# A change to a kernel

A Trainium2 kernel in raw Bass. Each change is traced through the code before it is run; then its result is given, and at the end why.

## The inputs

From the reference program:

~~~python
kernel_name = 'mk_gnn_preln_d1_gnn_r64_586c95'
~~~

The reference program's inputs, by name, type and shape:

~~~text
x: float32 [100000, 160]
src: int32 [25000]
dst: int32 [25000]
edge_attr_3: float32 [25000, 3]
edge_attr_64: float32 [25000, 64]
L0_gnn_W_skip0: float32 [64, 96]
L0_gnn_W_skip1: float32 [32, 32]
L0_gnn_W_nl0: float32 [64, 64]
L0_gnn_W_nl1: float32 [32, 32]
L0_gnn_W_fc1: float32 [64, 64]
L0_gnn_W_fc2: float32 [64, 224]
L0_gnn_W_out_s: float32 [96, 96]
L0_gnn_W_out_v: float32 [128, 32]
~~~

## The kernel

This version passes the check below. Parts that the changes do not touch are left out, as marked.

~~~python
from contextlib import ExitStack
import concourse.bass as bass
from concourse import mybir
ALU = mybir.AluOpType
ACT = mybir.ActivationFunctionType
F32 = mybir.dt.float32
F16 = mybir.dt.float16
BF16 = mybir.dt.bfloat16
I32 = mybir.dt.int32
AX_X = mybir.AxisListType.X
P = 128
EPS = 1e-5
def gnn_layer(nc, x, src, dst, edge_vec, edge_feat_t, w_skip0, w_skip1, w_nl0, w_nl1,
              w_fc1, w_fc2, w_out_s, w_out_v, out):
    N, F = x.shape
    S = w_skip0.shape[0]
    V = w_skip1.shape[0]
    SG = w_skip0.shape[1]
    W = w_fc2.shape[1]
    Z = SG + 3 * V
    assert (S, V, F, SG, W) == (64, 32, 160, 96, 224)
    ET, NT = src.shape
# ... lines 23 to 29 stand in the diff
    LAST_P = (N - (NM - 1) * MN) // G
# ... lines 31 to 37 stand in the diff
    TS = 256
    messages = nc.dram_tensor("messages", (1 + ET * NT, MW), F32).ap()
    with ExitStack() as ctx:
        def sb(name, shape, dt=F32):
            return ctx.enter_context(nc.sbuf_tensor(name, shape, dt))
# ... lines 43 to 77 stand in the diff
        wnl_a = sb("wnl_a", [P, S + 2 * V])
        wnl_z = sb("wnl_z", [P, 4 * V])
        wfc1 = sb("wfc1", [2 * EF, 2 * EF])
        wfc2 = sb("wfc2", [2 * EF, W])
# ... lines 82 to 94 stand in the diff
        zeros_w = sb("zeros_w", [ET, P])
        row0 = sb("row0", [1, MW])
        U = 4
# ... lines 98 to 130 left out
        macro_base = sb("macro_base", [ET, 1])
        iota_key = sb("iota_key", [ET, MN])
# ... lines 133 to 140 stand in the diff
        ob = sb("ob", [P, U, G, F])
        s_in = sem("s_in")
        s_pad = sem("s_pad")
        s_w = sem("s_w")
        s_clr = sem("s_clr")
        s_const = sem("s_const")
        s_gp_steps = sem("s_gp_steps")
        s_dve_steps = sem("s_dve_steps")
        s_tab = sem("s_tab")
# ... lines 150 to 152 left out
        s_held = sem("s_held")
        b_hot = sem("b_hot")
        b_pre = sem("b_pre")
# ... lines 156 to 162 stand in the diff
        b_rows_sb = sem("b_rows_sb")
        b_most = sem("b_most")
        b_fin = sem("b_fin")
# ... lines 166 to 193 left out
        class Nodes:
            def __init__(self, name):
# ... lines 196 to 202 left out
                self.norm = sem(f"{name}_norm")
                self.norm_d = sem(f"{name}_norm_d")
# ... lines 205 to 212 stand in the diff
                self.res = sem(f"{name}_res")
                self.st = [sem(f"{name}_st{u}") for u in range(U)]
# ... lines 215 to 238 left out
        def wait(eng, s, value):
            if not (isinstance(value, int) and value <= 0):
                eng.wait_ge(s, value)
        def earlier(q, b, depth, per):
            return q // depth * per if isinstance(q, int) else (q - b) * (per // depth)
# ... lines 244 to 250 stand in the diff
            round_b(NT // BR - 1)
        def tile_exists(t):
            return not isinstance(t, int) or 0 <= t < NT
        def groups(eng, body):
# ... lines 255 to 268 left out
        def macros(eng, body):
# ... lines 270 to 275 left out
            for i in range(U + U * full, NM):
                body(i, i % U)
        def macro_exists(i):
            return not isinstance(i, int) or 0 <= i < NM
        with ExitStack() as psum_ctx:
            def ps(name, shape, dt=F32):
# ... lines 282 to 289 stand in the diff
            p_w = bank[1][0:ET, :].rearrange("p (t c) -> p t c", c=TS)[:, :, 0:W]
            p_x = bank[2][0:ET, :].rearrange("p (t c) -> p t c", c=TS)[:, :, 0:F]
            p_xs = p_x[:, :, 0:S]
            p_xv = p_x[:, :, S:F].rearrange("p t (i k) -> p t i k", i=3)
            p_m = bank[3][0:ET, 0:2 * (V + Z)].rearrange("p (t c) -> p t c", c=V + Z)
# ... lines 295 to 297 left out
            q_z = [bank[2 + h][:, :].rearrange("p (t c) -> p t c", c=TS) for h in range(2)]
            block = psum_ctx.enter_context(nc.Block())
            @block.sync
            def _(sp):
                sp.dma_start(src_i[:], src).then_inc(s_in, 16)
                sp.dma_start(vec[:], edge_vec).then_inc(s_in, 16)
                sp.wait_ge(s_pad, 1)
                sp.dma_start(dst_i[0:ET, :], dst).then_inc(s_in, 16)
                sp.wait_ge(s_clr, 1)
# ... lines 307 to 364 left out
                sp.wait_ge(b_fin, 1)
# ... lines 366 to 368 left out
            def _(pool):
                pool.memset(dst_i[:], 0).then_inc(s_pad, 1)
                pool.memset(neg_half[:], -0.5).then_inc(s_const, 1)
                pool.memset(ident[:], 0.0).then_inc(s_gp_steps, 1)
# ... lines 373 to 379 stand in the diff
                pool.affine_select(out=tri_before[:], in_=tri_before[:], compare_op=ALU.is_ge, fill=1.0, base=0,
                                   pattern=[[-1, ET]], channel_multiplier=1).then_inc(s_const, 1)
                pool.affine_select(out=tri_rest[:], in_=tri_rest[:], compare_op=ALU.is_gt, fill=1.0, base=0,
                                   pattern=[[1, ET]], channel_multiplier=-1).then_inc(s_const, 1)
                def gathers(q, b):
                    wait(pool, e_norm, q - D + 1)
                    pool.wait_ge(e_idx, q + 1)
                    pool.sem_inc(s_held, 1)
                    for t in range(GE):
                        pool.indirect_dma_start(xg[:, b, t, :], None, x[:, :],
                                                bass.IndirectOffsetOnAxis(ap=dst_g[:, b, t:t + 1], axis=0)
                                                ).then_inc(e_x[b], 16)
                def scales(q, b):
                    pool.wait_ge(e_var, q + 1)
# ... lines 394 to 408 stand in the diff
                    if within(q + 3):
                        gathers(q + 3, (b + 3) % D)
                    if within(q + 2):
                        scales(q + 2, (b + 2) % D)
                    if within(q - 1):
# ... lines 414 to 419 left out
                        pool.tensor_tensor(cr_a[:, :, 2, :], w4xv[:, :, 0, :],
                                           h[:, :, 1:2].to_broadcast((ET, GE, V)), ALU.mult).then_inc(e_gp, 1)
# ... lines 422 to 450 left out
                pool.wait_ge(b_fin, 1)
# ... lines 452 to 455 left out
                pool.wait_ge(b_fin, 1)
                with pool.If(pool.value_load(most_i[0:1, 0:1]) > CAP):
                    pool.iota(iota_i[:], pattern=[[1, 4], [G, P]], base=0, channel_multiplier=0).then_inc(r_iota, 1)
                    nodes(redo, True)
            @block.vector
            def _(dve):
                steps = [0]
                def link(ins):
                    steps[0] += 1
                    ins.then_inc(s_dve_steps, 1)
                    dve.wait_ge(s_dve_steps, steps[0])
                for t in (wfc1, wo_v, wo_u, wsk_a, wsk_z, wnl_a, wnl_z, row0, zeros_w):
# ... lines 468 to 498 stand in the diff
                    last.then_inc(chain, 1)
                    dve.wait_ge(chain, base + 1)
                    dve.tensor_tensor(sums[:, 0, :], stat[:, :, 1], stat[:, :, 4], ALU.subtract)
                    dve.tensor_tensor(sums[:, 1, :], stat[:, :, 2], stat[:, :, 5], ALU.add)
                    dve.tensor_tensor(sums[:, 2, :], stat[:, :, 1], stat[:, :, 4], ALU.add).then_inc(chain, 1)
                    if meanwhile[0]:
                        meanwhile[0]()
                    dve.wait_ge(chain, base + 2)
                    dve.tensor_tensor(sums[:, 3, :], sums[:, 0, :], sums[:, 0, :], ALU.mult)
                    dve.tensor_scalar(sums[:, 1, :], sums[:, 1, :], 1.0 / F, EPS, ALU.mult, ALU.add).then_inc(chain, 1)
                    if meanwhile[1]:
                        meanwhile[1]()
                    dve.wait_ge(chain, base + 3)
                    dve.scalar_tensor_tensor(out=sums[:, 4, :], in0=sums[:, 3, :], scalar=0.25,
                                             in1=sums[:, 1, :], op0=ALU.mult, op1=ALU.add).then_inc(done, 1)
                def shift(bias, sums, rstd):
                    return dve.scalar_tensor_tensor(out=bias, in0=sums[:, 2, :], scalar=-0.5, in1=rstd,
                                                    op0=ALU.mult, op1=ALU.mult)
                def shift_e(q, b):
                    dve.wait_ge(e_pw, q + 1)
                    shift(e_bias[:, b, :], e_sum[:, b, :, :], e_rstd[:, b, :]).then_inc(e_ln, 1)
                def stats_e(q, b):
# ... lines 521 to 553 stand in the diff
                    h = hat[:, bass.ds(p * GE, GE), :]
                    dve.wait_ge(e_wsb, p + 1)
# ... lines 556 to 559 left out
                    dve.tensor_tensor(w4xv[:], w[:, :, W - V:W].unsqueeze(2).to_broadcast((ET, GE, 3, V)),
                                      p_xv, ALU.mult).then_inc(e_w4xv, 1)
                    dve.tensor_tensor(xvh[:], h3.to_broadcast((ET, GE, 3, V)), p_xv, ALU.mult).then_inc(e_dot, 1)
# ... lines 563 to 566 left out
                    dve.tensor_tensor(parts[:, :, :, 0:V],
                                      w[:, :, 2 * S:2 * S + V].unsqueeze(2).to_broadcast((ET, GE, 3, V)),
                                      p_xv, ALU.mult).then_inc(e_px, 1)
                    dve.wait_ge(e_dot, 3 * p + 1)
                    dve.tensor_tensor(dot[:, 0, :, :], xvh[:, :, 0, :], xvh[:, :, 1, :], ALU.add).then_inc(e_dot, 1)
# ... lines 572 to 584 left out
                def complete(p, c):
# ... lines 586 to 593 left out
                    dve.tensor_copy(msg[:, c, :, LOCAL:NODE + 1], place_of[:, bass.ds(p * GE, GE), :]).then_inc(e_fix, 1)
# ... lines 595 to 607 left out
                def nodes(n, every, parts=(OPEN, ROUNDS)):
                    def stats_n(i, u, meanwhile=(None, None)):
                        dve.wait_ge(n.x[u], earlier(i, u, U, 16) + 16)
                        wait(dve, n.norm, 2 * (i - U) + 2)
# ... lines 612 to 625 stand in the diff
                            wait(dve, n.st[u], earlier(i, u, U, 16))
                        dve.wait_ge(n.sg, 2 * i + h + 1)
                        z = q_z[h]
                        o = ob[:, u, 4 * h:4 * h + 4, :]
                        dve.tensor_tensor(o[:, :, 0:S], z[:, :, 0:S], sg[:, h, :, 0:S], ALU.mult)
                        dve.tensor_tensor(o[:, :, S:F].rearrange("p t (i k) -> p t i k", i=3),
                                          z[:, :, SG:Z].rearrange("p t (i k) -> p t i k", i=3),
                                          sg[:, h, :, S:SG].unsqueeze(2).to_broadcast((P, 4, 3, V)),
                                          ALU.mult).then_inc(n.mul, 1)
                    def residual(i, u):
                        dve.wait_ge(n.mul, 2 * i + 2)
                        dve.tensor_tensor(ob[:, u, :, :], ob[:, u, :, :], xb[:, u, :, :], ALU.add).then_inc(n.res, 1)
                    def places(i):
                        def chunk(k, b):
                            c = i * NC + k
                            dve.wait_ge(r_m[b], (c + (2 if b == 0 else 1)) // 2 * 16 if isinstance(c, int)
# ... lines 642 to 656 left out
                    def norm_last(i, u):
                        wait(dve, n.t, 2 * (i - 2) + 2)
                        dve.wait_ge(n.ln, i + 1)
                        for g in (3, 7):
                            dve.tensor_scalar(nn[:, u % 2, g // 4, :, 3], xb[:, u, g, :], n_rstd[:, u, g:g + 1],
                                              n_bias[:, u, g:g + 1], ALU.mult, ALU.add).then_inc(n.norm_d, 1)
# ... lines 663 to 671 left out
                    def round_n(i, u):
# ... lines 673 to 676 left out
                            norm_last(i + 1, (u + 1) % U)
# ... lines 678 to 684 stand in the diff
                            stats_n(i + 2, (u + 2) % U, hots)
                        else:
                            for h in hots:
# ... lines 688 to 709 left out
                for j in range(2):
                    same, cross = slice(2 * V * j, 2 * V * j + V), slice(2 * V * j + V, 2 * V * j + 2 * V)
                    dve.tensor_scalar(wo_v[same, :], wo_v[same, :], 1.0 / 32.0, None, ALU.mult)
                    last = dve.tensor_scalar(wo_v[cross, :], wo_v[cross, :], 1.5 ** 0.5 / 32.0, None, ALU.mult)
# ... lines 714 to 716 left out
                dve.wait_ge(b_fin, 1)
# ... lines 718 to 725 left out
            def _(act):
                act.wait_ge(s_tab, 1)
                act.activation(vec_r[:], vec_d2[:], ACT.Sqrt).then_inc(s_sqrt, 1)
                def norm_e(q, b, tiles):
                    act.wait_ge(e_ln, q + 1)
                    wait(act, e_t, q - 1)
                    for t in tiles:
                        last = act.activation(hn[:, b % 2, :, t], xg[0:ET, b, t, :], ACT.Relu,
# ... lines 734 to 757 stand in the diff
                        p = q - 2
                        if within(p):
                            act.wait_ge(e_tt, GE * p + t + 1)
                            wait(act, e_m, GE * p + t - 1)
                            act.activation(tpt[:, t % 2, :], p_tt, ACT.Copy).then_inc(e_ttsb, 1)
                    def put(p, c, j):
                        if within(p):
                            act.wait_ge(e_m, GE * p + 2 * j + 2)
                            if j == 0:
                                wait(act, e_st[c], earlier(p, c, 2, 16))
                            act.activation(msg[:, c, 2 * j:2 * j + 2, :], p_m, ACT.Copy).then_inc(e_msb, 1)
                    if within(q):
# ... lines 770 to 772 left out
                        act.activation(hz[:, c, :], p_tz, ACT.Copy).then_inc(e_ht, 1)
# ... lines 774 to 787 left out
                    if within(q):
                        act.wait_ge(e_w, q + 1)
                        wait(act, e_tp, q - 1)
                        act.activation(w_sb[:, c, :, :], p_w, ACT.Copy).then_inc(e_wsb, 1)
                    if isinstance(q, int) and q == NG + 1:
                        nodes(main, False, (OPEN,))
                def nodes(n, every, parts=(OPEN, ROUNDS)):
                    def norm(i, u, h):
                        act.wait_ge(n.ln, i + 1)
                        wait(act, n.t, 2 * (i - 2) + h + 1)
                        for g in range(4 * h, 4 * h + 3):
                            last = act.activation(nn[:, u % 2, h, :, g % 4], xb[:, u, g, :], ACT.Relu,
                                                  bias=n_bias[:, u, g:g + 1], scale=n_rstd[:, u, g:g + 1])
                        last.then_inc(n.norm, 1)
                    def evacuate(i, h):
                        act.wait_ge(n.t, 2 * i + h + 1)
# ... lines 804 to 819 stand in the diff
                        act.activation(sg[:, h, :, :], q_z[h][:, :, 0:SG], ACT.Sigmoid).then_inc(n.sg, 1)
                    def rows_of(i, u):
                        wait(act, n.g[u], earlier(i, u, U, 64))
                        act.activation(slot_m[:, u, :], slots_i[:, bass.ds(i * BPM, BPM)], ACT.Copy).then_inc(n.idx, 1)
                    if OPEN in parts:
                        norm(0, 0, 0)
                        norm(0, 0, 1)
                        if not every:
                            act.wait_ge(b_fin, 1)
                            for i in range(U):
                                rows_of(i, i)
# ... lines 831 to 851 stand in the diff
                            rows_of(i + 4, u)
# ... lines 853 to 856 left out
                act.wait_ge(b_fin, 1)
                with act.If(act.value_load(most_i[0:1, 0:1]) > CAP):
                    nodes(redo, True)
# ... lines 860 to 897 stand in the diff
                pe.wait_ge(s_w, 16 * len(weight_loads))
                idt = ident[0:ET, 0:ET]
                TURN = (0, SG, SG + P)
# ... lines 901 to 908 left out
                def round_e(q, b):
                    p, c = q - 2, b % 2
                    def turn(t, p=p, c=c):
# ... lines 912 to 916 left out
                        for i in range(3):
                            last = pe.transpose(p_tt[:, i * ET:(i + 1) * ET], tp[:, c, t, TURN[i]:TURN[i] + P], idt)
                        last.then_inc(e_tt, 1)
                    def project(t):
# ... lines 921 to 928 left out
                        pe.matmul(p_m[:, t % 2, 0:SG], a[0:SG, 0:ET], wo_s[:], start=(t % 2 == 0), stop=True,
                                  skip_group_check=True)
                        pe.matmul(p_m[:, t % 2, SG:SG + 2 * V], a[:, ET:2 * ET], wo_v[:], start=False, stop=True,
                                  skip_group_check=True)
                        last = pe.matmul(p_m[:, t % 2, SG + 2 * V:Z + V], a[:, 2 * ET:3 * ET], wo_u[:],
                                         start=False, stop=True, skip_group_check=True)
                        last.then_inc(e_m, 1)
                    def weights(tiles):
# ... lines 937 to 941 left out
                        for t in tiles:
                            part = slice(EF * (t // 2), EF * (t // 2) + EF)
                            last = pe.matmul(p_w[:, t, :], hid[part, t % 2 * ET:(t % 2 + 1) * ET], wfc2[part, :],
# ... lines 945 to 963 left out
                    if within(q):
                        wait(pe, e_px, q)
                        for t in range(GE):
                            pe.matmul(p_x[:, t, 0:P], ht[:, c, t * ET:(t + 1) * ET], wnl_a[:],
                                      start=(t % 2 == 0), stop=True, skip_group_check=True)
                            if t % 2 == 1:
                                j = t // 2
                                last = pe.matmul(p_x[:, 2 * j:2 * j + 2, P:F], hz[:, c, :],
# ... lines 972 to 976 left out
                def nodes(n, every):
# ... lines 978 to 984 left out
                    def skip(i, h):
# ... lines 986 to 988 left out
                        for t in range(4):
                            pe.matmul(z[:, t, 0:F], nt_a[:, h, t * P:(t + 1) * P], wsk_a[:], start=(t % 2 == 0),
                                      stop=False, skip_group_check=True)
                            if t % 2 == 1:
                                j = t // 2
                                pe.matmul(z[:, 2 * j:2 * j + 2, F:Z], nt_z[:, h, :],
# ... lines 995 to 1008 stand in the diff
                            for t in range(RC):
                                pe.wait_ge(n.hot, (i * NC + k) * RC + t + 1)
                                for g in range(G):
                                    last = pe.matmul(q_z[g // 4][:, g % 4, 0:Z], key_hot[:, t % 2, g * P:g * P + P],
                                                     again[:, b, t, 0:Z], start=False, stop=True, skip_group_check=True)
                                last.then_inc(r_used, 1)
                        chunks(pe, chunk)
                        for h in range(2):
                            pe.matmul(q_z[h][:, 0, 0:Z], zeros_w[:], again[:, 0, 0, 0:Z], start=False, stop=True,
                                      skip_group_check=True).then_inc(n.z, 1)
# ... lines 1019 to 1070 left out
~~~

## The check

Each version is built for the chip and then run in the instruction-level simulator with its race detector on. The run must end, and the outputs must be finite and agree with the reference within bounds. A version can fail by a data race, a semaphore race, a deadlock, NaN or inf, wrong values, a read of memory that it has not written, or a refusal by the build. The simulator fills memory that was never written with NaN and refuses most reads of bytes that still belong to an earlier tile.

## Change 1, to the kernel above

~~~diff
--- before.py
+++ after.py
@@ -23,7 +23,7 @@
     GE = 4
     NG = NT // GE
     EF = w_fc1.shape[0]
-    assert NT % GE == 0 and NT % 8 == 0
+    assert NT % GE == 0
     G = 8
     MN = P * G
     NM = -(-N // MN)
@@ -31,7 +31,10 @@
     assert N % G == 0
     BPM = G // 2
     NB = NM * BPM
-    CAP = P
+    CAP = P // 2
+    BR, BLOCK, BATCH = 20, 10, 5
+    W_EVEN, W_ODD, SHARE, ROUND = 2.0 ** 4, 2.0 ** -12, 2.0 ** 16, 1.5 * 2.0 ** 23
+    assert NT % BR == 0 and BR == 2 * BLOCK and BLOCK * ET < 2048 and ET * NT < 2 ** 15
     MW = 200
     LOCAL, NODE = Z, Z + 1
     TU = SG + 6 * V
@@ -43,35 +46,47 @@
         def sem(name):
             return ctx.enter_context(nc.semaphore(name))
         ident = sb("ident", [P, P])
-        tri_before = sb("tri_before", [ET, ET], BF16)
-        tri_rest = sb("tri_rest", [ET, ET], BF16)
-        ones_bf = sb("ones_bf", [ET, ET], BF16)
+        tri_before = sb("tri_before", [ET, ET], F16)
+        tri_rest = sb("tri_rest", [ET, ET], F16)
+        ones_h = sb("ones_h", [ET, ET], F16)
         iota_i = sb("iota_i", [P, 512], I32)
         iota_bin = sb("iota_bin", [P, NB], F16)
-        iota_slot = sb("iota_slot", [P, CAP], F16)
-        iota_local = sb("iota_local", [P, 2 * P])
-        zeros_bf = sb("zeros_bf", [P, NB], BF16)
+        iota_slot = sb("iota_slot", [P, P], F16)
+        iota_local = sb("iota_local", [P, P])
+        zeros_h = sb("zeros_h", [P, NB], F16)
         neg_half = sb("neg_half", [P, G])
         ones = sb("ones", [P, 1])
         src_i = sb("src_i", [ET, NT], I32)
         dst_i = sb("dst_i", [P, NT], I32)
-        row_i = sb("row_i", [ET, 1], I32)
+        row_i = sb("row_i", [ET, BLOCK], I32)
         tmp_a = sb("tmp_a", [ET, NT], I32)
         tmp_b = sb("tmp_b", [ET, NT], I32)
+        tmp_c = sb("tmp_c", [ET, NT], I32)
         bin_of = sb("bin_of", [ET, NT])
         place_of = sb("place_of", [ET, NT, 2])
-        tile_no = sb("tile_no", [ET, NT])
-        neg_tile = sb("neg_tile", [ET, NT])
-        row_no = sb("row_no", [ET, 1])
+        odd = sb("odd", [ET, NT])
+        weight = sb("weight", [ET, NT])
+        first_slot = sb("first_slot", [ET, NT])
+        rounder = sb("rounder", [ET, BATCH])
+        unit = sb("unit", [ET, NT])
+        unit_odd = sb("unit_odd", [ET, NT])
+        sign = sb("sign", [ET, NT])
+        row_no = sb("row_no", [ET, BLOCK])
+        neg_row = sb("neg_row", [ET, BLOCK])
+        part_i = sb("part_i", [P, 1], I32)
+        unit_of_slot = sb("unit_of_slot", [P, 1])
         vec = sb("vec", [ET, NT, 3])
         vec_sq = sb("vec_sq", [ET, NT, 3])
         vec_d2 = sb("vec_d2", [ET, NT])
         vec_r = sb("vec_r", [ET, NT])
         vec_n = sb("vec_n", [ET, 2, NT])
         hat = sb("hat", [ET, NT, 4])
-        slots_i = sb("slots_i", [CAP, NB], I32)
-        tab_row = sb("tab_row", [CAP, NB])
-        most = sb("most", [ET, 1])
+        slots_i = sb("slots_i", [P, NB], I32)
+        tab_row = sb("tab_row", [P, 2, NB])
+        empty = sb("empty", [P, 2, NB])
+        whole = sb("whole", [ET, NB])
+        rest = sb("rest", [ET, NB])
+        most = sb("most", [ET, 4])
         most_i = sb("most_i", [ET, 1], I32)
         wsk_a = sb("wsk_a", [P, SG + 2 * V])
         wsk_z = sb("wsk_z", [P, 4 * V])
@@ -82,13 +97,15 @@
         wo_s = sb("wo_s", [S + V, SG])
         wo_v = sb("wo_v", [P, 2 * V])
         wo_u = sb("wo_u", [P, 2 * V])
-        BR = 8
-        bin_hot = sb("bin_hot", [ET, BR, NB], BF16)
+        bin_hot = sb("bin_hot", [ET, BR, NB], F16)
         rank_junk = sb("rank_junk", [ET, 2, NB], BF16)
         rank = sb("rank", [ET, BR])
-        off_slot = sb("off_slot", [ET, GE, CAP])
-        slot_t = sb("slot_t", [ET, GE, CAP], BF16)
-        slot_r = sb("slot_r", [ET, GE, CAP], BF16)
+        both = sb("both", [ET, 2, BATCH])
+        share = sb("share", [ET, 2, BATCH])
+        evens = sb("evens", [ET, 2, BATCH])
+        slot = sb("slot", [ET, BR])
+        off_slot = sb("off_slot", [ET, 2, P])
+        slot_v = sb("slot_v", [ET, BLOCK, P], F16)
         D = 4
         msg = sb("msg", [ET, 2, GE, Z + V])
         hu = sb("hu", [ET, GE, 3, V])
@@ -133,8 +150,7 @@
         key_hot = sb("key_hot", [ET, 2, MN])
         slot_m = sb("slot_m", [P, U, BPM], I32)
         mg = sb("mg", [P, U, BPM, MW])
-        hot = sb("hot", [P, 2, BPM, 2 * P])
-        off = sb("off", [P, 2 * P])
+        hot = sb("hot", [P, 2, BPM, P])
         nt_a = sb("nt_a", [P, 2, 4 * P])
         nt_z = sb("nt_z", [P, 2, P])
         sg = sb("sg", [P, 2, 4, SG])
@@ -156,7 +172,10 @@
         b_rank = sem("b_rank")
         b_off = sem("b_off")
         b_slot = sem("b_slot")
-        b_row = sem("b_row")
+        b_split = sem("b_split")
+        b_share = sem("b_share")
+        b_dec = sem("b_dec")
+        b_empty = sem("b_empty")
         b_const = sem("b_const")
         b_tab = sem("b_tab")
         b_end = sem("b_end")
@@ -205,8 +224,6 @@
                 self.t = sem(f"{name}_t")
                 self.ht = sem(f"{name}_ht")
                 self.hot = sem(f"{name}_hot")
-                self.off = sem(f"{name}_off")
-                self.hot_a = sem(f"{name}_hot_a")
                 self.z = sem(f"{name}_z")
                 self.sg = sem(f"{name}_sg")
                 self.mul = sem(f"{name}_mul")
@@ -244,7 +261,7 @@
         def edge_tiles(eng, body):
             def round_b(q):
                 for k in range(BR):
-                    body(q * BR + k, k)
+                    body(q * BR + k, k, q)
             round_b(0)
             with eng.Fori(1, NT // BR - 1) as q:
                 round_b(q)
@@ -282,8 +299,7 @@
                 return psum_ctx.enter_context(nc.psum_tensor(name, shape, dt))
             bank = [ps(f"bank{i}", [P, 1024]) for i in range(4)]
             p_cnt = [bank[0][0:ET, 512 * j:512 * j + NB] for j in range(2)]
-            p_tile = bank[1][:, 0:NB]
-            p_row = bank[2][:, 0:NB]
+            p_tab = [bank[1][:, 0:NB], bank[2][:, 0:NB]]
             p_t = bank[0][:, 0:GE * ET]
             p_h = p_t[:, 0:2 * ET]
             p_tz = bank[0][:, 512:512 + ET]
@@ -373,7 +389,8 @@
                 pool.memset(tri_before[:], 0.0).then_inc(s_gp_steps, 1)
                 pool.memset(tri_rest[:], 0.0).then_inc(s_gp_steps, 1)
                 pool.iota(iota_i[:], pattern=[[1, 512]], base=0, channel_multiplier=0).then_inc(s_const, 1)
-                pool.iota(row_i[:], pattern=[[1, 1]], base=1, channel_multiplier=1).then_inc(s_const, 1)
+                pool.iota(row_i[:], pattern=[[ET, BLOCK]], base=1, channel_multiplier=1).then_inc(s_const, 1)
+                pool.iota(part_i[:], pattern=[[0, 1]], base=0, channel_multiplier=1).then_inc(s_const, 1)
                 pool.wait_ge(s_gp_steps, 3)
                 pool.affine_select(out=ident[:], in_=ident[:], compare_op=ALU.not_equal, fill=1.0, base=0,
                                    pattern=[[-1, P]], channel_multiplier=1).then_inc(s_const, 1)
@@ -394,15 +411,31 @@
                     pool.tensor_tensor(e_rstd[:, b, :], e_sum[:, b, 4, :], neg_half[0:ET, 0:GE], ALU.pow).then_inc(e_pw, 1)
                 gathers(0, 0)
                 gathers(1, 1)
-                def tile_b(t, k):
-                    wait(pool, b_tab, t - GE + 1)
-                    pool.wait_ge(b_rank, t + 1)
-                    pool.sem_inc(s_held, 1)
-                    pool.tensor_scalar(slot_r[:, k % GE, :], iota_slot[0:ET, :], rank[:, k:k + 1], row_no[:, 0:1],
-                                       ALU.is_equal, ALU.mult).then_inc(b_row, 1)
+                def tile_b(t, k, q):
+                    if k % BATCH == BATCH - 1:
+                        n, b, first = BR // BATCH * q + k // BATCH, k // BATCH % 2, k - BATCH + 1
+                        tiles = bass.ds(t - BATCH + 1, BATCH)
+                        ranks = rank[:, first:k + 1]
+                        pool.wait_ge(b_rank, t + 1)
+                        wait(pool, b_slot, t - BR + 1)
+                        pool.tensor_tensor(both[:, b, :], ranks, unit[:, tiles], ALU.mult).then_inc(b_split, 1)
+                        pool.tensor_tensor(share[:, b, :], ranks, unit_odd[:, tiles], ALU.mult).then_inc(b_share, 1)
+                        pool.wait_ge(b_split, 4 * n + 1)
+                        pool.tensor_tensor(evens[:, b, :], both[:, b, :], rounder[:], ALU.add).then_inc(b_split, 1)
+                        pool.wait_ge(b_share, 2 * n + 1)
+                        pool.tensor_tensor(share[:, b, :], share[:, b, :], first_slot[:, tiles], ALU.add).then_inc(b_share, 1)
+                        pool.wait_ge(b_split, 4 * n + 2)
+                        pool.tensor_tensor(evens[:, b, :], evens[:, b, :], rounder[:], ALU.subtract).then_inc(b_split, 1)
+                        pool.wait_ge(b_split, 4 * n + 3)
+                        pool.tensor_tensor(evens[:, b, :], evens[:, b, :], sign[:, tiles], ALU.mult).then_inc(b_split, 1)
+                        pool.wait_ge(b_split, 4 * n + 4)
+                        pool.wait_ge(b_share, 2 * n + 2)
+                        pool.tensor_tensor(slot[:, first:k + 1], evens[:, b, :], share[:, b, :], ALU.add).then_inc(b_dec, 1)
+                    if isinstance(t, int) and t == BLOCK:
+                        scales(0, 0)
+                    if isinstance(t, int) and t == BR - 1:
+                        scales(1, 1)
                 pool.wait_ge(b_const, 1)
-                scales(0, 0)
-                scales(1, 1)
                 edge_tiles(pool, tile_b)
                 gathers(2, 2)
                 def round_e(q, b):
@@ -468,31 +501,27 @@
                     last = dve.memset(t[:], 0.0)
                 link(last)
                 link(dve.memset(row0[:, LOCAL:LOCAL + 1], -1.0))
-                dve.memset(ones_bf[:], 1.0)
+                dve.memset(ones_h[:], 1.0)
                 dve.memset(ones[:], 1.0)
-                dve.memset(zeros_bf[:], 0.0).then_inc(s_clr, 1)
+                dve.memset(zeros_h[:], 0.0).then_inc(s_clr, 1)
                 dve.wait_ge(s_in, 48)
                 def rows_of(q, b):
                     wait(dve, e_x[b], earlier(q, b, D, 64))
                     dve.tensor_copy(dst_g[:, b, :], dst_i[:, bass.ds(q * GE, GE)]).then_inc(e_idx, 1)
                 for q in range(D):
                     rows_of(q, q)
-                dve.wait_ge(s_const, 6)
-                link(dve.tensor_tensor(vec_sq[:], vec[:], vec[:], ALU.mult))
-                link(dve.tensor_tensor(vec_d2[:], vec_sq[:, :, 0], vec_sq[:, :, 1], ALU.add))
-                dve.tensor_tensor(vec_d2[:], vec_d2[:], vec_sq[:, :, 2], ALU.add).then_inc(s_tab, 1)
+                dve.wait_ge(s_const, 7)
                 dve.tensor_copy(iota_bin[:], iota_i[:, 0:NB])
-                dve.tensor_copy(iota_slot[:], iota_i[:, 0:CAP])
-                dve.tensor_copy(iota_local[:], iota_i[:, 0:2 * P])
-                link(dve.tensor_scalar(tmp_a[:], src_i[:], 10, 2, ALU.logical_shift_right, ALU.logical_shift_left))
-                link(dve.tensor_scalar(tmp_b[:], src_i[:], 1, BPM - 1, ALU.logical_shift_right, ALU.bitwise_and))
-                link(dve.tensor_tensor(bin_of[:], tmp_a[:], tmp_b[:], ALU.add))
-                link(dve.tensor_scalar(tmp_a[:], src_i[:], 3, P - 1, ALU.logical_shift_right, ALU.bitwise_and))
-                link(dve.tensor_scalar(tmp_b[:], src_i[:], 1, 7, ALU.bitwise_and, ALU.logical_shift_left))
-                link(dve.tensor_tensor(place_of[:, :, 0], tmp_a[:], tmp_b[:], ALU.add))
-                dve.tensor_copy(place_of[:, :, 1], src_i[:])
-                dve.tensor_copy(tile_no[:], iota_i[0:ET, 0:NT])
-                link(dve.tensor_copy(row_no[:], row_i[:]))
+                dve.tensor_copy(iota_slot[:], iota_i[:, 0:P])
+                dve.tensor_copy(iota_local[:], iota_i[:, 0:P])
+                dve.tensor_scalar(tmp_a[:], src_i[:], 10, 2, ALU.logical_shift_right, ALU.logical_shift_left)
+                dve.tensor_scalar(tmp_c[:], src_i[:], 1, None, ALU.bitwise_and)
+                link(dve.tensor_scalar(tmp_b[:], src_i[:], 1, 2, ALU.logical_shift_right, ALU.bitwise_and))
+                link(dve.tensor_tensor(tmp_a[:], tmp_a[:], tmp_b[:], ALU.add))
+                dve.tensor_tensor(bin_of[:], tmp_a[:], tmp_c[:], ALU.add)
+                link(dve.tensor_scalar(tmp_b[:], src_i[:], 1, 1, ALU.logical_shift_right, ALU.bitwise_and))
+                link(dve.tensor_copy(odd[:], tmp_b[:]))
+                link(dve.tensor_scalar(weight[:], odd[:], W_ODD - W_EVEN, W_EVEN, ALU.mult, ALU.add))
                 def layer_norm(rows, stat, sums, chain, base, done, meanwhile=(None, None)):
                     for t in range(rows.shape[1]):
                         last = dve.bn_stats(stat[:, t, :], rows[:, t, :])
@@ -521,33 +550,75 @@
                     dve.wait_ge(e_x[b], earlier(q, b, D, 64) + 64)
                     wait(dve, e_norm, q - D + 1)
                     layer_norm(xg[0:ET, b, :, :], e_stat[:, b, :, :], e_sum[:, b, :, :], e_sums, 3 * q, e_var)
-                dve.memset(most[:], 0.0)
-                dve.tensor_scalar(neg_tile[:], tile_no[:], -1.0, None, ALU.mult).then_inc(b_const, 1)
+                dve.memset(empty[:, 0, :], 0.0)
+                link(dve.memset(empty[:, 1, :], 0.5))
                 def bins_of(t, k):
                     wait(dve, b_tab, t - BR + 1)
-                    dve.tensor_scalar(bin_hot[:, k, :], iota_bin[0:ET, :], bin_of[:, bass.ds(t, 1)], None,
-                                      ALU.is_equal).then_inc(b_hot, 1)
+                    dve.tensor_scalar(bin_hot[:, k, :], iota_bin[0:ET, :], bin_of[:, bass.ds(t, 1)],
+                                      weight[:, bass.ds(t, 1)], ALU.is_equal, ALU.mult).then_inc(b_hot, 1)
                 for t in range(4):
                     bins_of(t, t)
-                stats_e(0, 0)
-                stats_e(1, 1)
-                shift_e(0, 0)
-                def tile_b(t, k):
+                dve.tensor_scalar(first_slot[:], odd[:], float(CAP), None, ALU.mult)
+                dve.memset(rounder[:], ROUND)
+                dve.tensor_scalar(unit[:], odd[:], 1.0 / W_ODD / W_EVEN - W_EVEN ** -2, W_EVEN ** -2, ALU.mult, ALU.add)
+                dve.tensor_scalar(unit_odd[:], odd[:], SHARE / W_ODD / W_EVEN, None, ALU.mult)
+                dve.tensor_scalar(sign[:], odd[:], -SHARE - 1.0, 1.0, ALU.mult, ALU.add)
+                dve.tensor_copy(row_no[:], row_i[:])
+                link(dve.tensor_copy(unit_of_slot[:], part_i[:]))
+                dve.tensor_scalar(neg_row[:], row_no[:], -1.0, None, ALU.mult).then_inc(b_const, 1)
+                link(dve.tensor_scalar(unit_of_slot[:], unit_of_slot[:], float(CAP), None, ALU.is_ge))
+                link(dve.tensor_scalar(unit_of_slot[:], unit_of_slot[:], 1.0 / W_ODD - 1.0 / W_EVEN, 1.0 / W_EVEN,
+                                       ALU.mult, ALU.add))
+                link(dve.tensor_tensor(vec_sq[:], vec[:], vec[:], ALU.mult))
+                link(dve.tensor_tensor(vec_d2[:], vec_sq[:, :, 0], vec_sq[:, :, 1], ALU.add))
+                dve.tensor_tensor(vec_d2[:], vec_d2[:], vec_sq[:, :, 2], ALU.add).then_inc(s_tab, 1)
+                link(dve.tensor_scalar(tmp_a[:], src_i[:], 3, P - 1, ALU.logical_shift_right, ALU.bitwise_and))
+                dve.tensor_copy(place_of[:, :, 0], tmp_a[:])
+                dve.tensor_copy(place_of[:, :, 1], src_i[:])
+                def tile_b(t, k, q):
+                    if k % BLOCK == 3 and not (isinstance(t, int) and t < BR):
+                        m = 2 * q + k // BLOCK - 2
+                        r = k // BLOCK % 2
+                        dve.wait_ge(b_tab, t - 13)
+                        dve.scalar_tensor_tensor(out=empty[:, r, :], in0=p_tab[r], scalar=0.0, in1=empty[:, r, :],
+                                                 op0=ALU.is_equal, op1=ALU.add).then_inc(b_empty, 1)
                     wait(dve, b_rank, t - 1)
+                    wait(dve, b_dec, BR // BATCH * q + k // BATCH + 1 - BR // BATCH)
                     dve.wait_ge(b_pre, t + 1)
                     dve.tensor_tensor_reduce(out=rank_junk[:, k % 2, :], in0=bin_hot[:, k, :], in1=p_cnt[k % 2], scale=1.0,
                                              scalar=0.0, op0=ALU.mult, op1=ALU.add,
                                              accum_out=rank[:, k:k + 1]).then_inc(b_rank, 1)
                     if tile_exists(t + 4):
                         bins_of(t + 4, (k + 4) % BR)
+                    if isinstance(t, int) and t == BATCH:
+                        stats_e(0, 0)
+                    if isinstance(t, int) and t == BLOCK + BATCH:
+                        stats_e(1, 1)
+                    if isinstance(t, int) and t == BR - 1:
+                        shift_e(0, 0)
                 edge_tiles(dve, tile_b)
                 dve.wait_ge(b_end, 1)
-                dve.reduce_max(most[:], p_cnt[(NT - 1) % 2], AX_X).then_inc(b_most, 1)
-                dve.wait_ge(b_most, 1)
-                dve.tensor_copy(most_i[:], most[:])
+                total = p_cnt[(NT - 1) % 2]
+                link(dve.tensor_scalar(whole[:], total, 1.0 / W_EVEN, ROUND, ALU.mult, ALU.add))
+                link(dve.tensor_scalar(whole[:], whole[:], ROUND, None, ALU.subtract))
+                dve.reduce_max(most[:, 0:1], whole[:], AX_X)
+                link(dve.scalar_tensor_tensor(out=rest[:], in0=total, scalar=1.0 / W_EVEN, in1=whole[:],
+                                              op0=ALU.mult, op1=ALU.subtract))
+                dve.reduce_max(most[:, 1:2], rest[:], AX_X)
+                for r in range(2):
+                    last = dve.scalar_tensor_tensor(out=empty[:, r, :], in0=p_tab[r], scalar=0.0, in1=empty[:, r, :],
+                                                    op0=ALU.is_gt, op1=ALU.mult)
+                link(last)
                 dve.wait_ge(b_rows_sb, 1)
-                dve.scalar_tensor_tensor(out=slots_i[:], in0=p_tile, scalar=float(ET), in1=tab_row[:],
-                                         op0=ALU.mult, op1=ALU.add).then_inc(b_fin, 1)
+                dve.tensor_scalar(most[:, 2:3], most[:, 1:2], SHARE, None, ALU.mult)
+                for r in range(2):
+                    last = dve.scalar_tensor_tensor(out=tab_row[:, r, :], in0=empty[:, r, :], scalar=2.0 * BLOCK * ET,
+                                                    in1=tab_row[:, r, :], op0=ALU.mult, op1=ALU.add)
+                link(last)
+                dve.tensor_tensor(most[:, 3:4], most[:, 0:1], most[:, 2:3], ALU.max)
+                link(dve.tensor_tensor(empty[:, 0, :], tab_row[:, 0, :], tab_row[:, 1, :], ALU.add))
+                dve.tensor_copy(most_i[:], most[:, 3:4])
+                dve.tensor_scalar(slots_i[:], empty[:, 0, :], float(ET * NT), None, ALU.min).then_inc(b_fin, 1)
                 def products(p, c):
                     w = w_sb[:, c, :, :]
                     h3 = hat[:, bass.ds(p * GE, GE), 0:3].unsqueeze(3)
@@ -612,14 +683,14 @@
                         wait(dve, n.norm_d, 2 * (i - U) + 2)
                         layer_norm(xb[:, u, :, :], n_stat[:, u, :, :], n_sum[:, u, :, :], n.c, 3 * i, n.var,
                                    meanwhile)
-                    def hot_n(i, u, bins=range(BPM - 1)):
+                    def hot_n(i, u, bins=range(BPM)):
                         if 0 in bins:
                             dve.wait_ge(n.g[u], earlier(i, u, U, 64) + 64)
                             wait(dve, n.z, 2 * (i - 2) + 2)
                         for k in bins:
                             last = dve.tensor_scalar(hot[:, u % 2, k, :], iota_local[:], mg[:, u, k, LOCAL:LOCAL + 1],
                                                      None, ALU.is_equal)
-                        if BPM - 2 in bins:
+                        if BPM - 1 in bins:
                             last.then_inc(n.hot, 1)
                     def gate(i, u, h):
                         if h == 0:
@@ -678,7 +749,7 @@
                         if macro_exists(i - 1):
                             residual(i - 1, (u + 3) % U)
                         if macro_exists(i + 1) and not every:
-                            hots = [lambda b=b: hot_n(i + 1, (u + 1) % U, b) for b in (range(0, 2), range(2, BPM - 1))]
+                            hots = [lambda b=b: hot_n(i + 1, (u + 1) % U, b) for b in (range(0, 2), range(2, BPM))]
                         else:
                             hots = [None, None]
                         if macro_exists(i + 2):
@@ -734,24 +805,23 @@
                                               bias=e_bias[:, b, t:t + 1], scale=e_rstd[:, b, t:t + 1])
                     if GE - 1 in tiles:
                         last.then_inc(e_norm, 1)
-                norm_e(0, 0, range(GE))
                 act.wait_ge(b_const, 1)
-                def slots_of(t, k):
-                    act.activation(slot_t[:, k % GE, :], off_slot[:, k % GE, :], ACT.Relu,
-                                   bias=tile_no[:, bass.ds(t, 1)], scale=neg_tile[:, bass.ds(t, 1)]).then_inc(b_slot, 1)
-                def tile_b(t, k):
-                    wait(act, b_tab, t - GE + 1)
-                    wait(act, b_off, t)
-                    act.wait_ge(b_rank, t + 1)
-                    act.activation(off_slot[:, k % GE, :], iota_slot[0:ET, :], ACT.Abs, bias=rank[:, k:k + 1],
+                def tile_b(t, k, q):
+                    act.wait_ge(b_dec, BR // BATCH * q + k // BATCH + 1)
+                    act.activation(off_slot[:, k % 2, :], iota_slot[0:ET, :], ACT.Abs, bias=slot[:, k:k + 1],
                                    scale=-1.0).then_inc(b_off, 1)
-                    if tile_exists(t - 1):
-                        slots_of(t - 1, (k - 1) % BR)
+                    wait(act, b_tab, t - BLOCK + 1)
+                    act.wait_ge(b_off, t + 1)
+                    r = k % BLOCK
+                    act.activation(slot_v[:, r, :], off_slot[:, k % 2, :], ACT.Relu, bias=row_no[:, r:r + 1],
+                                   scale=neg_row[:, r:r + 1]).then_inc(b_slot, 1)
+                    if isinstance(t, int) and t == BR - 1:
+                        norm_e(0, 0, range(GE))
                 edge_tiles(act, tile_b)
-                act.wait_ge(b_off, NT)
-                slots_of(NT - 1, (NT - 1) % BR)
                 act.wait_ge(b_end, 1)
-                act.activation(tab_row[:], p_row, ACT.Copy).then_inc(b_rows_sb, 1)
+                for r in range(2):
+                    last = act.activation(tab_row[:, r, :], p_tab[r], ACT.Copy, scale=unit_of_slot[:, 0:1])
+                last.then_inc(b_rows_sb, 1)
                 def round_e(q, b):
                     c = b % 2
                     def take(t):
@@ -804,16 +874,6 @@
                         wait(act, n.z, 2 * i + h - 1)
                         act.activation(nt_a[:, h, :], q_t[h], ACT.Relu)
                         act.activation(nt_z[:, h, :], q_tz[h], ACT.Relu).then_inc(n.ht, 1)
-                    def distances(i, u):
-                        act.wait_ge(n.g[u], earlier(i, u, U, 64) + 64)
-                        wait(act, n.hot_a, i)
-                        act.activation(off[:], iota_local[:], ACT.Abs, bias=mg[:, u, BPM - 1, LOCAL:LOCAL + 1],
-                                       scale=-1.0).then_inc(n.off, 1)
-                    def last_hot(i, u):
-                        wait(act, n.z, 2 * (i - 2) + 2)
-                        act.wait_ge(n.off, i + 1)
-                        act.activation(hot[:, u % 2, BPM - 1, :], off[:], ACT.Relu, bias=ones[:, 0:1],
-                                       scale=-1.0).then_inc(n.hot_a, 1)
                     def sigmoids(i, h):
                         act.wait_ge(n.z, 2 * i + h + 1)
                         wait(act, n.mul, 2 * i + h - 1)
@@ -831,21 +891,14 @@
                     if ROUNDS not in parts:
                         return
                     evacuate(0, 0)
-                    if not every:
-                        distances(0, 0)
-                        last_hot(0, 0)
                     def round_n(i, u):
                         if macro_exists(i - 1):
                             sigmoids(i - 1, 1)
                         evacuate(i, 1)
                         if macro_exists(i + 1):
                             norm(i + 1, (u + 1) % U, 0)
-                            if not every:
-                                distances(i + 1, (u + 1) % U)
                         sigmoids(i, 0)
                         if macro_exists(i + 1):
-                            if not every:
-                                last_hot(i + 1, (u + 1) % U)
                             evacuate(i + 1, 0)
                             norm(i + 1, (u + 1) % U, 1)
                         if macro_exists(i + 4) and not every:
@@ -860,38 +913,37 @@
             @block.tensor
             def _(pe):
                 pe.wait_ge(b_hot, 1)
-                for o in (p_cnt[0], p_cnt[1], p_tile, p_row):
-                    pe.matmul(o, zeros_bf[0:ET, 0:o.shape[0]], zeros_bf[0:ET, :], start=True, stop=False,
+                for o in (*p_cnt, *p_tab):
+                    pe.matmul(o, zeros_h[0:ET, 0:o.shape[0]], zeros_h[0:ET, :], start=True, stop=False,
                               skip_group_check=True)
                 def count(k, tri, of):
                     return pe.matmul(p_cnt[k % 2], tri[:], bin_hot[:, of % BR, :], start=False, stop=False,
                                      skip_group_check=True)
-                def table(t, k):
+                def table(t, k, q):
+                    if k % BLOCK == 0:
+                        wait(pe, b_empty, 2 * q + k // BLOCK - 1)
                     pe.wait_ge(b_slot, t + 1)
-                    pe.wait_ge(b_row, t + 1)
-                    for o, slot in ((p_tile, slot_t), (p_row, slot_r)):
-                        last = pe.matmul(o, slot[:, k % GE, :], bin_hot[:, k, :], start=False, stop=False,
-                                         skip_group_check=True)
-                    last.then_inc(b_tab, 1)
+                    pe.matmul(p_tab[k // BLOCK % 2], slot_v[:, k % BLOCK, :], bin_hot[:, k, :], start=False, stop=False,
+                              skip_group_check=True).then_inc(b_tab, 1)
                 count(0, tri_before, 0).then_inc(b_pre, 1)
                 pe.wait_ge(b_hot, 2)
-                count(1, ones_bf, 0)
+                count(1, ones_h, 0)
                 count(1, tri_before, 1).then_inc(b_pre, 1)
-                def tile_b(t, k):
+                def tile_b(t, k, q):
                     if tile_exists(t + 2):
                         pe.wait_ge(b_hot, t + 3)
                     pe.wait_ge(b_rank, t + 1)
                     count(k, tri_rest, k)
                     if tile_exists(t + 2):
-                        count(k, ones_bf, k + 1)
+                        count(k, ones_h, k + 1)
                         count(k, tri_before, k + 2).then_inc(b_pre, 1)
-                    if tile_exists(t - 2):
-                        table(t - 2, (k - 2) % BR)
+                    if tile_exists(t - BLOCK):
+                        table(t - BLOCK, (k - BLOCK) % BR, q if k >= BLOCK else q - 1)
                 edge_tiles(pe, tile_b)
-                table(NT - 2, (NT - 2) % BR)
-                table(NT - 1, (NT - 1) % BR)
-                for o in (p_cnt[0], p_cnt[1], p_tile, p_row):
-                    last = pe.matmul(o, zeros_bf[0:ET, 0:o.shape[0]], zeros_bf[0:ET, :], start=False, stop=True,
+                for t in range(NT - BLOCK, NT):
+                    table(t, t % BR, t // BR)
+                for o in (*p_cnt, *p_tab):
+                    last = pe.matmul(o, zeros_h[0:ET, 0:o.shape[0]], zeros_h[0:ET, :], start=False, stop=True,
                                      skip_group_check=True)
                 last.then_inc(b_end, 1)
                 pe.wait_ge(b_fin, 1)
@@ -995,14 +1047,12 @@
                                           wsk_z[:, 2 * V * j:2 * V * j + 2 * V],
                                           start=False, stop=every, skip_group_check=True)
                     def add(i, u, h):
-                        if h == 0:
-                            pe.wait_ge(n.hot, i + 1)
-                        else:
-                            pe.wait_ge(n.hot_a, i + 1)
-                        for t in range(4):
-                            g = 4 * h + t
-                            last = pe.matmul(q_z[h][:, t, 0:Z], hot[:, u % 2, g // 2, (g % 2) * P:(g % 2) * P + P],
-                                             mg[:, u, g // 2, 0:Z], start=False, stop=True, skip_group_check=True)
+                        pe.wait_ge(n.hot, i + 1)
+                        for t in (0, 2, 1, 3):
+                            slots = slice(CAP * (t // 2), CAP * (t // 2) + CAP)
+                            pair = 2 * h + t % 2
+                            last = pe.matmul(q_z[h][:, t, 0:Z], hot[slots, u % 2, pair, :], mg[slots, u, pair, 0:Z],
+                                             start=False, stop=True, skip_group_check=True)
                         last.then_inc(n.z, 1)
                     def add_every(i):
                         def chunk(k, b):
~~~

### Trace

1. The hunks, in order.
- CAP becomes 64; BR, BLOCK, BATCH = 20, 10, 5 and the weights 2^4, 2^-12, 2^16 appear.
- Buffers: F16 for the one-hots; new `unit`, `sign`, `slot`, `slot_v`, `empty`, `tab_row[P,2,NB]`; `hot` is halved and `off` goes.
- Semaphores: `b_row`, `n.off`, `n.hot_a` go; `b_split`, `b_share`, `b_dec`, `b_empty` come. `edge_tiles` also passes `q`.
- PSUM: `p_tab` replaces `p_tile` and `p_row`, still in `bank[1]` and `bank[2]`.
- Pool decodes ranks in batches. DVE weights bins, counts empty tables and rebuilds `slots_i`. ACT makes `slot_v` from `slot`. PE does one table matmul per tile, ten tiles late.
- Node phase: all `hot` on DVE; `add` contracts 64 slots.

2. Bin mapping. For group g = src & 7, `bin_of` is (src>>10)*4 + ((src>>1)&2) + (src&1), and `odd` is (src>>1)&1. In `add`, g = 4h+t, `pair = 2*h + t%2`, and the slot half is t//2. Take g=6: bin 2, odd 1; h=1, t=2 gives pair 2, slots 64..127. These agree. `place_of` is now (src>>3)&127, matched by the 128-wide `iota_local`.

3. Rank decoding. `p_cnt` holds 16*Ne + 2^-12*No. An even edge gets rank 256Ne + 2^-8 No, and unit 2^-8 gives Ne + 2^-16 No. An odd edge gets 2^-8 Ne + 2^-24 No, and unit 2^8 gives the same number. Adding and subtracting 1.5*2^23 leaves Ne. Even slot: Ne. Odd slot: -65536Ne + (65536Ne + No + 64) = 64+No. With counts near 64 every term fits 24 bits, and the affine constants such as 16 - 2^-12 are exact. `rank_junk` is BF16, but `rank`, the accumulator output, is F32 and VectorE computes in fp32.

4. Constants before use. `s_const` now has seven increments: neg_half, iota_i, row_i, part_i, ident, tri_before, tri_rest; DVE waits for 7. `tmp_b` is rewritten only after the linked add that read it. `weight` and `odd` are linked before `bins_of`. `first_slot` through `row_no` precede the increment of `b_const`, which Pool and ACT both await. `unit_of_slot` finishes later, but ACT reads it only after `b_end`, which follows every `b_rank`, and those follow it on DVE's FIFO queue.

5. Pool batch by hand, q=0, k=4: n=0. `both` moves b_split to 1, `share` moves b_share to 1, and `evens` follows at 2, 3, 4. The slot write waits for 4 and b_share 2, so each dependent Pool pair has a wait. Middle trip q=2, k=14: n=10, waits 41..44, b_share 21 and 22. Reusing `share[:, b]` two batches later follows the waits inside the batch between. `rank` is overwritten after `b_dec` >= n-3, which covers batch n-4, the one holding those columns. `slot` is rewritten after `b_slot` >= t-19, so tile t-20 has been read.

6. ACT and PE. `off_slot[:, k%2]` is overwritten two tiles later; `b_off` of the tile between, on a FIFO queue, covers its reader. `slot_v[:, r]` waits for `b_tab` >= t-9, so tile t-10 is consumed. The row number reaches 10*ET < 2048, exact in F16. `bins_of(t)` waits for `b_tab` >= t-19, so the table of t-20 has released `bin_hot`.

7. Empty counting. DVE at t=23 awaits b_tab 10 (block 0 complete) and makes b_empty 1. PE at t=30 calls `table(20, 0, 1)`, awaiting b_empty 1. At t=40 it calls `table(30, 10, 1)`, awaiting 2, made at DVE t=33. The last check, t=NT-7, is block NT/10-3, so the total is NT/10-2. The tail `table(NT-10, 10, NT//20-1)` asks for exactly that. While DVE reads one parity, PE can write only the other parity's bank. An entry filled in block 2j has seen j empties: row 1+p+ET*(20j+r). Odd blocks start from 0.5, which adds 10*ET. Unfilled entries become 0 through `is_gt` and `mult`, so they select row 0.

8. Can the lag deadlock? PE at t needs b_slot t-9; the batch of tile t-10 ends by t-6, already ranked. DVE at t needs table t-14 (PE at t-4) and, for `bins_of(t+4)`, table t-16. The moved normalisation runs DVE t=5 `stats_e(0,0)`, Pool t=10 `scales(0,0)`, DVE t=19 `shift_e`, ACT t=19 `norm_e`. Followed back to the engine it starts from, each chain of links comes to an earlier tile, so no cycle appears. Who awaits `s_sqrt` is in lines left out.

9. Overflow test. `whole` is Ne and `rest` is 2^-16 No, scaled by 2^16, so `most` is the larger count. Each read of `most` has a `link` after its producer, and the branch compares with CAP=64, matching the 64 slots of each half. `tensor_scalar` to I32 and the min at ET*NT keep indices in range.

10. Does anything order DVE and ACT at the end? Both await `b_end`. ACT runs `act.activation(tab_row[:, r, :], p_tab[r], ACT.Copy, ...)`. DVE reads `p_tab[r]` in the `is_gt` operation before `dve.wait_ge(b_rows_sb, 1)`. No semaphore separates these two reads of one bank. The Trainium skill's PSUM page counts read against read of two engines as a collision when simultaneous. Neither access writes, so no bytes depend on the order. DVE first runs three `p_cnt` or `whole` passes with link waits and two reductions, while ACT starts two short copies at once, so the reads probably do not meet in time. This remains open for a detector that works by bank order alone.

11. `add` and row tiles. Halves 0..63 and 64..127 are different row tiles, which must not write one bank together. With TS=256, t=0,1 lie in the first 2 KiB bank of `q_z[h]` and t=2,3 in the second. With the slot half at t//2, slots 0..63 go only to the first bank and slots 64..127 only to the second. Both operands use the same partition slice, and `skip` used the full array. `hot_n` covers four bins over (0,2) and (2,4); n.hot is raised at bin 3, and both halves of `add` await it. Rewriting `hot` still awaits `n.z`.

12. Weighing. The arithmetic, counts and buffer reuse close. The riskiest new access is the table read during accumulation, closed by `wait(pe, b_empty, 2 * q + k // BLOCK - 1)`. The one open point is the unordered pair of reads in step 10, a possible bank conflict rather than a certain one. The forecast is a pass, with a bank conflict as the main alternative.

Verdict before the run: it passes the check (chance of passing: 66 in 100).

### Result

The version failed with a data race.

~~~text
PsumBankConflict: PSUM bank conflict (core 0): DVE READ(bank1) and the earlier Activation READ(bank1) both use PSUM bank 2, partitions 0-31, and nothing orders them: the earlier instruction is Activation instruction #406 and engine DVE is only synchronized with Activation instructions through #405.
Prior Instruction I-6843 : ACT Activation wait:S[b_end]>=1 out=[dt.float32@tab_row_set:[[784, 128], [1, 392]]] in=[dt.float32@bank1_set:[[1024, 128], [1, 392]], 0, dt.float32@unit_of_slot_set:[[1, 128], [1, 1]], 0] func=ActivationFunctionType.Copy 
Current Instruction I-2769 : DVE TensorScalarPtr out=[dt.float32@empty_set:[[784, 128], [1, 392]]] in=[dt.float32@bank1_set:[[1024, 128], [1, 392]], 0, dt.float32@empty_set:[[784, 128], [1, 392]]] op0=AluOpType.is_gt reverse0=False op1=AluOpType.mult reverse1=False apply_transpose=False is_tensor_scalar_addr=False is_scalar_tensor_tensor=True is_tensor_tensor_scan=False negate_second_output=False 
~~~

## Trying a fix

Step 10 found it: the message's Activation instruction #406 is the `tab_row` copy of `p_tab[0]` (`bank1`, PSUM bank 2), and DVE's `is_gt` read is ordered only through #405. `dve.wait_ge(b_rows_sb, 1)` must stand before that loop, covering both table banks.

~~~diff
--- before.py
+++ after.py
@@ -606,9 +606,9 @@
                                               op0=ALU.mult, op1=ALU.subtract))
                 dve.reduce_max(most[:, 1:2], rest[:], AX_X)
+                dve.wait_ge(b_rows_sb, 1)
                 for r in range(2):
                     last = dve.scalar_tensor_tensor(out=empty[:, r, :], in0=p_tab[r], scalar=0.0, in1=empty[:, r, :],
                                                     op0=ALU.is_gt, op1=ALU.mult)
                 link(last)
-                dve.wait_ge(b_rows_sb, 1)
                 dve.tensor_scalar(most[:, 2:3], most[:, 1:2], SHARE, None, ALU.mult)
                 for r in range(2):
~~~

`b_rows_sb` rises with the second ACT copy, behind the first on the same in-order queue, so both bank reads precede DVE's. ACT waits only for `b_end` there, so no cycle forms, and no count changes. The moved wait still precedes DVE's rewrite of `tab_row`. The remaining risk is a fault hidden behind this one, likely in the later node phase with its new 64-slot matmuls. A pass is the likelier result. Chance of passing: 83 in 100.

The patched version passed the check.

The run confirms that, with both ACT table copies ordered before DVE's `is_gt` reads, the check passes; the patched version was not run on a chip. The patch cures the fault by moving one existing wait. It gives up the freedom of DVE's two `empty` passes to run beside ACT's copies. Making ACT's copies wait for those passes would be another place to mend.

## Why change 1 failed

The rule is the Trainium skill's, on its PSUM page: two engines on one bank and quadrant at once collide, reads against reads included, so a semaphore has to order them.

Before the change ACT read `p_row` and DVE read `p_tile`, in different banks, and DVE's read also stood after the wait for `b_rows_sb`.

On a chip, reads that overlap raise `PSUM_COLLISION` and mostly return wrong data. Whether these would overlap is not run: DVE has five earlier passes, but no semaphore guarantees the gap. The hazard is real; harm on a given run is unsettled.

The trace in hindsight. Step 10 went wrong in its judgement. It found the exact pair, and stated "No semaphore separates these two reads of one bank", yet then argued "Neither access writes, so no bytes depend on the order" and "the reads probably do not meet in time". The first claim contradicts the skill's PSUM page, which measured ScalarE-read against VectorE-read as a collision with wrong data for the readers. The second puts estimated timing in place of an order.

The printed code was enough: both engines wait for `b_end`, both name `p_tab[r]`, and the failing version waits for `b_rows_sb` only after DVE's reads. Step 12 carried the error on: it named a bank conflict as the main alternative but ranked a missing order below a pass.

The recounts hold: seven `s_const` increments, `b_empty` ending at NT/10-2, `b_dec` at n-3, and the decoding of `rank`. The patched version keeps those lines and passed, with no second fault.

To carry over. When a change lets two engines access the same quadrant of one PSUM bank, look for the semaphore wait that orders the second access after the first; that both only read, or that estimated times keep them apart, does not order them.
